# A change to a kernel

A Trainium2 kernel in Tile. Each change is traced through the code before it is run; then its result is given, and at the end why.

## The reference

~~~python
import numpy as np
import jax
import jax.numpy as jnp
def _softmax(x, axis=-1):
    return jax.nn.softmax(x, axis=axis)
def _gelu(x):
    return jax.nn.gelu(x, approximate=True)
def _silu(x):
    return jax.nn.silu(x)
def _sigmoid(x):
    return jax.nn.sigmoid(x)
def _layernorm(x, axis=-1, eps=1e-5):
    m = jnp.mean(x, axis=axis, keepdims=True)
    v = jnp.var(x, axis=axis, keepdims=True)
    return (x - m) / jnp.sqrt(v + eps)
def _scatter_add(tgt, idx, src, axis=0):
    return tgt.at[idx].add(src)
def _segment_sum(src, seg, n):
    return jax.ops.segment_sum(src, seg, n)
kernel_name = 'mk_adj_resnorm_d2_adj_256_068f74'
def setup_inputs(seed: int = 0):
    np.random.seed(seed)
    _w = jnp.asarray
    def _rec_inputs():
        import jax
        import jax.numpy as jnp
        _gk = jax.random.key(seed)
        x = -0.0005207 + 1.001 * jax.random.normal(jax.random.fold_in(_gk, 1), (2708, 256), jnp.float32)
        _w = (1.0 + jnp.arange(2708, dtype=jnp.float32)) ** -0.5
        _w = _w / _w.mean()
        _pij = jnp.clip(0.00590842 * _w[:, None] * _w[None, :], 0.0, 1.0)
        _a = jax.random.uniform(jax.random.fold_in(_gk, 2), (2708, 2708)) < _pij
        _a = jnp.logical_or(_a, jnp.eye(2708, dtype=bool))
        _af = _a.astype(jnp.float32)
        _af = _af * jax.random.uniform(jax.random.fold_in(_gk, 3), (2708, 2708), jnp.float32, 0.05, 1)
        adj = _af
        return x, adj
    x, adj = _rec_inputs()
    def _L0_gnn_setup():
        import jax, jax.numpy as jnp
        import numpy as np
        D_IN = 256
        D_ATTN = 64
        STEPS = 2
        TOP_P = 0.9
        TAU = 1.0
        LN_EPS = 1e-05
        N_NODES = 8192
        def _top_p_attention(X, W1, W2, W3):
            q = X @ W1.T @ W2.T
            k = X @ W3.T
            logits = q @ k.T / TAU
            probs = jax.nn.softmax(logits, axis=-1)
            idx = jnp.argsort(-probs, axis=-1)
            sp = jnp.take_along_axis(probs, idx, axis=-1)
            cs = jnp.cumsum(sp, axis=-1)
            keep_sorted = cs - sp < TOP_P
            rows = jnp.arange(probs.shape[0])[:, None]
            mask = jnp.zeros(probs.shape, dtype=bool).at[rows, idx].set(keep_sorted)
            A = probs * mask
            return A / jnp.maximum(A.sum(-1, keepdims=True), 1e-12)
        key = jax.random.key(seed)
        ks = jax.random.split(key, 8)
        N, d, da, steps = (N_NODES, D_IN, D_ATTN, STEPS)
        X = jax.random.normal(ks[0], (N, d), dtype=jnp.float32)
        S = jax.random.uniform(ks[1], (N, N), dtype=jnp.float32)
        W1 = jax.random.normal(ks[2], (da, d), dtype=jnp.float32) / np.sqrt(d)
        W2 = jax.random.normal(ks[3], (da, da), dtype=jnp.float32) / np.sqrt(da)
        W3 = jax.random.normal(ks[4], (da, d), dtype=jnp.float32) / np.sqrt(d)
        U1 = jax.random.normal(ks[5], (steps, d, d), dtype=jnp.float32) / np.sqrt(d)
        U2 = jax.random.normal(ks[6], (steps, d, d), dtype=jnp.float32) / np.sqrt(d)
        ln_g = jnp.ones((d,), dtype=jnp.float32)
        ln_b = jnp.zeros((d,), dtype=jnp.float32)
        return {'X': X, 'S': S, 'W1': W1, 'W2': W2, 'W3': W3, 'U1': U1, 'U2': U2, 'ln_g': ln_g, 'ln_b': ln_b}
    _L0_gnn_all = _L0_gnn_setup()
    _L0_gnn_in = {k: v for k, v in _L0_gnn_all.items() if k in ('W1', 'W2', 'W3', 'U1', 'U2', 'ln_g', 'ln_b', )}
    del _L0_gnn_all
    def _L1_gnn_setup():
        import jax, jax.numpy as jnp
        import numpy as np
        N = 4096
        IN_F = 256
        OUT_F = 64
        H = 4
        NEG_SLOPE = 0.2
        key = jax.random.key(seed)
        k1, k2, k3, k4 = jax.random.split(key, 4)
        x = jax.random.normal(k1, (N, IN_F), dtype=jnp.float32)
        adj = jax.random.randint(k2, (N, N), 0, 2).astype(jnp.float32)
        limW = float(np.sqrt(6.0 / (IN_F + OUT_F)))
        W = jax.random.uniform(k3, (H, IN_F, OUT_F), minval=-limW, maxval=limW, dtype=jnp.float32)
        lima = float(np.sqrt(6.0 / (2 * OUT_F + 1)))
        a = jax.random.uniform(k4, (H, 2 * OUT_F, 1), minval=-lima, maxval=lima, dtype=jnp.float32)
        return {'x': x, 'adj': adj, 'W': W, 'a': a}
    _L1_gnn_all = _L1_gnn_setup()
    _L1_gnn_in = {k: v for k, v in _L1_gnn_all.items() if k in ('W', 'a', )}
    del _L1_gnn_all
    return {
        "x": x,
        "adj": adj,
        "L0_gnn_W1": _L0_gnn_in["W1"],
        "L0_gnn_W2": _L0_gnn_in["W2"],
        "L0_gnn_W3": _L0_gnn_in["W3"],
        "L0_gnn_U1": _L0_gnn_in["U1"],
        "L0_gnn_U2": _L0_gnn_in["U2"],
        "L0_gnn_ln_g": _L0_gnn_in["ln_g"],
        "L0_gnn_ln_b": _L0_gnn_in["ln_b"],
        "L1_gnn_W": _L1_gnn_in["W"],
        "L1_gnn_a": _L1_gnn_in["a"],
    }
def reference(x, adj, L0_gnn_W1, L0_gnn_W2, L0_gnn_W3, L0_gnn_U1, L0_gnn_U2, L0_gnn_ln_g, L0_gnn_ln_b, L1_gnn_W, L1_gnn_a):
    import jax
    import jax.numpy as jnp
    def _L0_gnn_ref(X, S, W1, W2, W3, U1, U2, ln_g, ln_b):
        import jax, jax.numpy as jnp
        import numpy as np
        D_IN = 256
        D_ATTN = 64
        STEPS = 2
        TOP_P = 0.9
        TAU = 1.0
        LN_EPS = 1e-05
        N_NODES = 8192
        def _top_p_attention(X, W1, W2, W3):
            q = X @ W1.T @ W2.T
            k = X @ W3.T
            logits = q @ k.T / TAU
            probs = jax.nn.softmax(logits, axis=-1)
            idx = jnp.argsort(-probs, axis=-1)
            sp = jnp.take_along_axis(probs, idx, axis=-1)
            cs = jnp.cumsum(sp, axis=-1)
            keep_sorted = cs - sp < TOP_P
            rows = jnp.arange(probs.shape[0])[:, None]
            mask = jnp.zeros(probs.shape, dtype=bool).at[rows, idx].set(keep_sorted)
            A = probs * mask
            return A / jnp.maximum(A.sum(-1, keepdims=True), 1e-12)
        N = X.shape[0]
        R = S + jnp.eye(N, dtype=X.dtype)
        R = R / R.sum(-1, keepdims=True)
        Z = jnp.zeros_like(X)
        Xf = X
        Xa = X
        for n in range(STEPS):
            A = _top_p_attention(Xa, W1, W2, W3)
            Xf = R @ Xf
            Xa = A @ Xa
            Z = Z + Xf @ U1[n].T + Xa @ U2[n].T
        h = X + Z
        mu = h.mean(-1, keepdims=True)
        var = jnp.mean((h - mu) ** 2, axis=-1, keepdims=True)
        return (h - mu) / jnp.sqrt(var + LN_EPS) * ln_g + ln_b
    def _L1_gnn_ref(x, adj, W, a):
        import jax, jax.numpy as jnp
        import numpy as np
        N = 4096
        IN_F = 256
        OUT_F = 64
        H = 4
        NEG_SLOPE = 0.2
        n = x.shape[0]
        h, _, fo = W.shape
        Wh = jnp.einsum('nd,hdo->nho', x, W)
        a_src = a[:, :fo, 0]
        a_dst = a[:, fo:, 0]
        s_i = jnp.einsum('nho,ho->nh', Wh, a_src)
        s_j = jnp.einsum('nho,ho->nh', Wh, a_dst)
        e = jax.nn.leaky_relu(s_i[:, None, :] + s_j[None, :, :], NEG_SLOPE)
        idx = jnp.arange(n)
        adj_sl = adj.at[idx, idx].set(1.0)
        mask = (adj_sl != 0)[:, :, None]
        e_masked = jnp.where(mask, e, -jnp.inf)
        attention = jax.nn.softmax(e_masked, axis=1)
        h_prime = jnp.einsum('ijh,jho->iho', attention, Wh)
        return h_prime.reshape(n, h * fo)
    x = _layernorm(x + _L0_gnn_ref(x, adj, L0_gnn_W1, L0_gnn_W2, L0_gnn_W3, L0_gnn_U1, L0_gnn_U2, L0_gnn_ln_g, L0_gnn_ln_b), axis=-1)
    x = _layernorm(x + _L1_gnn_ref(x, adj, L1_gnn_W, L1_gnn_a), axis=-1)
    return x
~~~

## The kernel

This version passes the check below. Parts that the changes do not touch are left out, as marked.

~~~python
from contextlib import ExitStack
import concourse.bass as bass
import concourse.tile as tile
from concourse import mybir
from concourse.masks import make_identity
from concourse._compat import with_exitstack
F32 = mybir.dt.float32
BF16 = mybir.dt.bfloat16
I32 = mybir.dt.int32
AF = mybir.ActivationFunctionType
ALU = mybir.AluOpType
AX = mybir.AxisListType
PSUM = bass.MemoryType.PSUM
P = 128
TOP_P = 0.9
LN_EPS = 1e-5
NEG_SLOPE = 0.2
CHUNK = 512
# ... lines 19 to 46 left out
):
    nc = tc.nc
    N, D = x.shape
    DA = w1T.shape[1]
    STEPS = u1T.shape[0]
    H, _, FO = gat_w.shape
    DC = D // P
    NT = (N + P - 1) // P
    rows = [P] * 16 + [110] * 6
    assert sum(rows) == N and len(rows) == NT
    off = [sum(rows[:t]) for t in range(NT + 1)]
    chunks = [(c, min(CHUNK, N - c)) for c in range(0, N, CHUNK)]
    HT = NT // 2
    groups = []
    for t in range(NT):
        if groups and len(groups[-1]) < 4 and rows[groups[-1][0]] == rows[t]:
            groups[-1].append(t)
        else:
            groups.append([t])
    assert STEPS == 2 and DC == 2 and DA == 64 and H * FO == D
    const = ctx.enter_context(tc.tile_pool(name="const", bufs=1))
    small = ctx.enter_context(tc.tile_pool(name="small", bufs=4))
    def by_tile(dst, src, nt0=0, nt1=NT):
        t = nt0
        while t < nt1:
# ... lines 72 to 74 left out
            nc.sync.dma_start(
                dst[: rows[t], t - nt0 : u - nt0, :],
                src[off[t] : off[u]].rearrange("(t p) d -> p t d", p=rows[t]),
            )
            t = u
    xe = const.tile([P, NT, D + 1], F32, name="xe")
    nc.gpsimd.memset(xe[:, :, D : D + 1], 1.0)
# ... lines 82 to 89 stand in the diff
    kept = ctx.enter_context(tc.tile_pool(name="kept", bufs=1, space=bass.MemoryType.DRAM))
    vd = [kept.tile([P, D], F32, name=f"v_{t}") for t in range(NT)]
    bad = const.tile([1, 1], I32, name="bad")
    g_sb = const.tile([P, D], F32, name="g_sb")
    b_sb = const.tile([P, D], F32, name="b_sb")
    nc.scalar.dma_start(g_sb, ln_g.partition_broadcast(P))
    nc.scalar.dma_start(b_sb, ln_b.partition_broadcast(P))
    LATE = 4
    x_late = const.tile([P, LATE, D], F32, name="x_late")
    engines = {nc.tensor.engine, nc.scalar.engine, nc.vector.engine, nc.gpsimd.engine}
    def load_x(dst):
        step = 4
        for t0 in range(0, NT, step):
            by_tile(dst[:, t0:, 0:D], x, t0, min(t0 + step, NT))
    def layernorm(dst, src, m):
        st = small.tile([P, 6], F32, name="ln_st")
# ... lines 106 to 119 stand in the diff
            nc.tensor.transpose(tp[:, c, :m], xe[:m, t, c * P : (c + 1) * P], ident[:m, :m])
        xT = pool.tile([P, DC, P], F32, name="xT")
        nc.scalar.copy(xT[:, :, :m], tp[:, 0:DC, :m])
        yield
        wp = room().rearrange("p a b -> p (a b)")
        for c in range(DC):
            nc.tensor.matmul(
                wp[:m, : D + 2 * H], xT[:, c, :m], wx[:, c, :],
                start=(c == 0), stop=(c == DC - 1),
            )
        nc.scalar.activation(sb[:m, t, :], wp[:m, D : D + H], AF.Exp)
        nc.scalar.activation(tj[:m, t, :], wp[:m, D : D + H], AF.Exp, scale=NEG_SLOPE - 1.0)
        nc.scalar.copy(s_src[:m, t, :], wp[:m, D + H : D + 2 * H])
        vt = pool.tile([P, D], F32, name="cs")
        for h in range(H):
            cols = slice(h * FO, (h + 1) * FO)
# ... lines 136 to 165 stand in the diff
    assert all(rows[t] == rows[span[0]] for span in spans for t in span)
    shared = [
        kept.tile([len(span) * H, rows[span[0]]], F32, name=f"shared{g}")
        for g, span in enumerate(spans)
    ]
    line = const.tile([GT * H, P], F32, name="line")
    def share(g, tr):
        span, m = spans[g], rows[spans[g][0]]
        k = len(span) * H
        nc.tensor.transpose(
            tr[:k, 0, :m],
            s_src[:m, span[0] : span[-1] + 1, :].rearrange("p t h -> p (t h)"), ident[:m, :m],
# ... lines 178 to 180 left out
    def spread(g, r):
        lines = shared[g].rearrange("(t h) m -> h t m", h=H)
# ... lines 183 to 189 left out
    def room(pool):
        return [
            pool.tile([P, N], F32, name="e")[:, : 2 * GW].rearrange("p (h i) -> p h i", h=2)
            for _ in range(2)
        ]
    def turned(e, m, n, pool, ps, copy):
        grp = groups[n]
        tr = ps.tile([P, 4, P], F32, name="tr")
        for q, t in enumerate(grp):
            nc.tensor.transpose(
                tr[: rows[t], q, :m], e[:m, off[t] : off[t + 1]], ident[:m, :m]
# ... lines 201 to 216 left out
    def general_layer0():
        with ExitStack() as l0:
            rowp = l0.enter_context(tc.tile_pool(name="rowp", bufs=2))
            w0 = l0.enter_context(tc.tile_pool(name="w0", bufs=1))
            w1_sb = w0.tile([P, DC, DA], F32, name="w1_sb")
            w3_sb = w0.tile([P, DC, DA], F32, name="w3_sb")
            w2_sb = w0.tile([P, DA], F32, name="w2_sb")
            u_sb = w0.tile([P, STEPS, 2, DC, D], F32, name="u_sb")
# ... lines 225 to 233 left out
            halves = w0.tile([P, NB], F32, name="halves")
            for k in range(NB):
                nc.gpsimd.memset(halves[:, k : k + 1], 2.0 ** (-k))
            keep = l0.enter_context(tc.tile_pool(name="keep", bufs=1))
            ep = l0.enter_context(tc.tile_pool(name="ep", bufs=2))
            wk = l0.enter_context(tc.tile_pool(name="wk", bufs=1))
            tpp = l0.enter_context(tc.tile_pool(name="tpp", bufs=4))
            adjp = l0.enter_context(tc.tile_pool(name="adjp", bufs=2))
            ps_lg = l0.enter_context(tc.tile_pool(name="ps_lg", bufs=2, space=PSUM))
            ps_tr = l0.enter_context(tc.tile_pool(name="ps_tr", bufs=2, space=PSUM))
            ps_ac = l0.enter_context(tc.tile_pool(name="ps_ac", bufs=2, space=PSUM))
            ps_sm = l0.enter_context(tc.tile_pool(name="ps_sm", bufs=2, space=PSUM))
            qT = keep.tile([P, N], F32, name="qT")
            kT = keep.tile([P, N], F32, name="kT")
            xf1 = keep.tile([P, NT, D], F32, name="xf1")
            xa1 = keep.tile([P, NT, D], F32, name="xa1")
            rinv = keep.tile([P, NT], F32, name="rinv")
            def project(s, t, src):
# ... lines 252 to 254 left out
                for c in range(DC):
                    nc.tensor.transpose(tp[:, c, :m], src[:m, c * P : (c + 1) * P], ident[:m, :m])
                xT = rowp.tile([P, DC, P], F32, name="xT")
                nc.scalar.copy(xT[:, :, :m], tp[:, :, :m])
                pj = ps_sm.tile([P, 3, P], F32, name="sm")
                for n, w in enumerate((w1_sb, w3_sb)):
                    for c in range(DC):
                        nc.tensor.matmul(
                            pj[lo:hi, n, :m], w[:, c, :], xT[:, c, :m],
# ... lines 264 to 290 left out
            def top_p(t, e, tau):
# ... lines 292 to 303 left out
                for k, j in enumerate(jumps):
# ... lines 305 to 310 left out
                    nc.vector.scalar_tensor_tensor(
                        cand[:m], hit[:m], down, cand[:m], op0=ALU.add, op1=ALU.mult
                    )
                bits = small.tile([P, NB], F32, name="bits")
                nc.vector.tensor_scalar(bits[:m], halves[:m], cand[:m], None, op0=ALU.mult)
                nc.vector.tensor_add(cand[:m], cand[:m], bits[:m, 1:2])
                for k in range(1, NB):
# ... lines 318 to 323 left out
                    nc.vector.scalar_tensor_tensor(
                        cand[:m], hit[:m], bits[:m, low : low + 1], cand[:m],
                        op0=ALU.subtract, op1=ALU.add,
# ... lines 327 to 332 left out
                same = wk.tile([P, N], BF16, name="same")
                n_same = small.tile([P, 1], F32, name="n_same")
                nc.vector.tensor_scalar(
                    same[:m], e[:m], theta[:m], None,
                    op0=ALU.is_equal, op1=ALU.add, accum_out=n_same[:m],
                )
                ntheta = small.tile([P, 1], F32, name="ntheta")
                nc.vector.tensor_scalar(ntheta[:m], theta[:m], -1.0, None, op0=ALU.mult)
                rth = small.tile([P, 1], F32, name="rth")
                nc.vector.reciprocal(rth[:m], theta[:m])
                above = small.tile([P, 1], F32, name="above")
                nc.vector.scalar_tensor_tensor(
                    above[:m], n_same[:m], ntheta[:m], mass[:m], op0=ALU.mult, op1=ALU.add
                )
                need = small.tile([P, 1], F32, name="need")
                nc.vector.tensor_sub(need[:m], tau[:m], above[:m])
                nc.vector.tensor_mul(need[:m], need[:m], rth[:m])
                nc.vector.tensor_scalar(need[:m], need[:m], 0.5, 1.0, op0=ALU.max, op1=ALU.add)
                count = wk.tile([P, N], F32, name="scr")
                nc.vector.tensor_tensor_scan(
                    count[:m], same[:m], same[:m], 0.0, op0=ALU.add, op1=ALU.max
# ... lines 354 to 357 left out
                nc.vector.scalar_tensor_tensor(
                    e[:m], same[:m], ntheta[:m], e[:m],
                    op0=ALU.mult, op1=ALU.add, accum_out=mass[:m],
                )
                rden = small.tile([P, 1], F32, name="rden")
                nc.vector.reciprocal(rden[:m], mass[:m])
                return rden
            def attend(t, e, rden, cur, dst):
                m = rows[t]
                ac = ps_ac.tile([P, CHUNK], F32, name="ac")
                def turn_next(n):
                    return turned(e, m, n, tpp, ps_tr, nc.scalar.copy) if n < len(groups) else None
                weigh(ac[:m, :D], turn_next(0), m, lambda j: cur[: rows[j], j, 0:D], turn_next)
                nc.scalar.activation(dst, ac[:m, :D], AF.Copy, scale=rden[:m])
            def walk(s, t, dst):
                m = rows[t]
                blk = adjp.tile([P, NT, P], F32, name="blk")
                by_tile(blk[:, :, :m], adjT[:, off[t] : off[t + 1]])
# ... lines 376 to 382 left out
                r = rinv[:m, t : t + 1]
                if s == 0:
                    rsum = small.tile([P, 1], F32, name="rsum")
                    nc.vector.tensor_scalar(rsum[:m], ac[:m, D : D + 1], 1.0, None, op0=ALU.add)
                    nc.vector.reciprocal(r, rsum[:m])
                own = rowp.tile([P, D], F32, name="own")
                nc.vector.tensor_add(own[:m], ac[:m, :D], cur[:m, t, 0:D])
                nc.vector.tensor_scalar(dst, own[:m], r, None, op0=ALU.mult)
            def finish(t, xf2, xa2):
                m = rows[t]
                terms = (xf1[:m, t, :], xa1[:m, t, :], xf2[:m], xa2[:m])
                yT = rowp.tile([P, STEPS * 2 * DC, P], F32, name="yT")
                for n in range(STEPS):
                    tp = ps_sm.tile([P, 2 * DC, P], F32, name="sm")
                    for k in range(2):
                        for c in range(DC):
                            nc.tensor.transpose(
                                tp[:, k * DC + c, :m],
                                terms[2 * n + k][:, c * P : (c + 1) * P], ident[:m, :m],
# ... lines 402 to 406 left out
                    nc.tensor.matmul(
                        zp[:m, :D], yT[:, n, :m], us[:, n, :],
                        start=(n == 0), stop=(n == STEPS * 2 * DC - 1),
                    )
                xt = xe[:m, t, 0:D]
                hh = rowp.tile([P, D], F32, name="hh")
                nc.vector.tensor_add(hh[:m], zp[:m, :D], xt)
                layernorm(hh[:m], hh[:m], m)
                nc.vector.tensor_mul(hh[:m], hh[:m], g_sb[:m])
                nc.vector.tensor_add(hh[:m], hh[:m], b_sb[:m])
                nc.vector.tensor_add(hh[:m], hh[:m], xt)
                layernorm(xt, hh[:m], m)
            for t in range(NT):
                project(0, t, xe[:, t, 0:D])
            for s in range(STEPS):
                cur = xe if s == 0 else xa1
                ahead = scores(s, 0)
                for t in range(NT):
                    m = rows[t]
# ... lines 426 to 430 left out
                    else:
                        xf = rowp.tile([P, D], F32, name="xf2")
                        xa = rowp.tile([P, D], F32, name="xa2")
# ... lines 434 to 438 left out
                    else:
                        finish(t, xf, xa)
            for t in range(NT):
                for _ in sources(t, rowp, lambda: ps_tr.tile([P, 4, P], F32, name="tr")):
# ... lines 443 to 453 stand in the diff
            l0.enter_context(tc.tile_pool(name=name, bufs=bufs, space=PSUM))
            for name, bufs in (("ps_lg", 2), ("ps_wk", 1), ("ps_at", 1), ("ps_tr", 2))
        )
        HN = N // 2
# ... lines 458 to 461 left out
        u_sb = w0.tile([P, 2, DC, STEPS, D], F32, name="u_sb")
        wkqk = w0.tile([P, DC, 3, DA], F32, name="wkqk")
        tmp = heldp.tile([P, D], F32, name="xa1")
        w1_raw = tmp[:, 0:P].rearrange("p (c e) -> p c e", c=DC)
        w2_sb = tmp[:DA, P : P + DA]
        w1_sb = heldp.tile([P, D], F32, name="xa1")[:DA].rearrange("p (c d) -> p c d", c=DC)
# ... lines 468 to 471 left out
        xm = keep.tile([P, NT, D], F32, name="xm")
# ... lines 473 to 476 left out
        def constant(name, value, width=1, pool=w0):
# ... lines 478 to 484 left out
        ones = constant("ones", 1.0, 1, const)
        place = w0.tile([P, 8], F32, name="place")
        for k in range(8):
            nc.gpsimd.memset(place[:, k : k + 1], float(k))
        facts = [
            [
                constant(f"fact{s}{k}", v, NT, const)
                for k, v in enumerate((1.0, 1.0, 0.0, float(sorted_[s]), 0.0))
            ]
            for s in range(STEPS)
        ]
        wants = const.tile([P, NT, SEGS], F32, name="wants")
# ... lines 497 to 510 stand in the diff
        nc.vector.tensor_copy(w1_sb, tr[:DA, 0:DC, :])
        for c in range(DC):
            tr = ps_tr.tile([P, 4, P], F32, name="tr")
            nc.tensor.matmul(
# ... lines 515 to 517 left out
        def project(s, c0, w, pj, xT, copy_q, copy_k):
            for lo, hi, h in ((c0, min(c0 + w, HN), 0), (max(c0, HN), c0 + w, 1)):
# ... lines 520 to 523 left out
                for c in range(DC):
                    nc.tensor.matmul(
                        pj[:, at], wkqk[:, c, h : h + 2].rearrange("p h e -> p (h e)"),
                        xT[:, c, at], start=(c == 0), stop=(c == DC - 1),
                    )
                copy_k(kT[s][here, lo - h * HN : hi - h * HN], pj[here, at])
                copy_q(qT[there, lo:hi], pj[there, at])
                nc.gpsimd.dma_start(qT[here, lo:hi], qT[there, lo:hi])
        def turn(src, m, tp, copy, xT=None):
            if xT is None:
                xT = rowp.tile([P, DC, P], F32, name="xT")
            for c in range(DC):
                nc.tensor.transpose(
                    tp[:, c, :m], src[:m, c * P : (c + 1) * P], ident[:m, :m]
# ... lines 538 to 540 left out
        def scores(s, t):
            m = rows[t]
            cols = slice(off[t], off[t + 1])
            e = ep.tile([P, N], F32, name="e")
            halves = e.rearrange("p (h n) -> p h n", h=2)
            zp = small.tile([P, 3], F32, name="zp")
            for n, (c0, w) in enumerate(pieces):
                lg = ps_lg.tile([P, 2, CHUNK], F32, name="lg")
                for h in range(2):
                    part = slice(h * DA, (h + 1) * DA)
                    nc.tensor.matmul(
                        lg[:m, h, :w], qT[part, cols], kT[s][part, c0 : c0 + w],
# ... lines 553 to 558 left out
                if n == 1:
                    yield
# ... lines 561 to 566 left out
        def new(name, m):
            return small.tile([P, 1], F32, name=name)[:m]
        def tally(t, e, rth, func, name):
            m = rows[t]
            acc = new(name, m)
            junk = wk.tile([P, HN], F32, name="junk").bitcast(BF16)
# ... lines 573 to 576 left out
        def survey(t, e, z, tau):
# ... lines 578 to 580 left out
            nc.gpsimd.tensor_scalar(
                y, y, LN2 / 2.0 ** 23, -127.0 * LN2, op0=ALU.mult, op1=ALU.add
            )
            nc.gpsimd.tensor_scalar(
                slope, y, -GUESS[2], -GUESS[1], op0=ALU.mult, op1=ALU.add
            )
            yield
# ... lines 588 to 590 left out
            nc.gpsimd.tensor_scalar(pos, sign, 0.5, N / 2 + 0.5, op0=ALU.mult, op1=ALU.add)
            nc.gpsimd.tensor_tensor(pos, pos, minus1[:m], op=ALU.pow)
            nc.gpsimd.tensor_mul(kept, tau, rth)
            yield
            over = tally(t, e, rth, AF.Relu, "over")
            yield
            nc.gpsimd.tensor_sub(kept, kept, over)
            nc.gpsimd.tensor_scalar(g, kept, -STEP[0], STEP[1], op0=ALU.mult, op1=ALU.add)
            nc.gpsimd.tensor_mul(g, g, pos)
            nc.gpsimd.tensor_scalar(g, g, 1.0 + STEP[0], STEP[3], op0=ALU.add, op1=ALU.min)
            nc.gpsimd.tensor_scalar(g, g, STEP[2], None, op0=ALU.max)
            nc.gpsimd.tensor_tensor(g, g, power[:m], op=ALU.pow)
            nc.gpsimd.tensor_mul(rth1, rth, g)
            sign = tally(t, e, rth1, AF.Sign, "sign")
            yield
            over = tally(t, e, rth1, AF.Relu, "over")
            yield
            return rth1, sign, over
        def bound(t, e, z, tau, rth, sign, over):
# ... lines 610 to 625 left out
            low, rest = new("low", m), new("rest", m)
# ... lines 627 to 642 left out
        def settle(s, t, e, cand, tau):
            m = rows[t]
            want = sorted_[s]
            _, nxt, most, above, left = (f[:m, t : t + 1] for f in facts[s])
            nc.vector.tensor_reduce(most, cand[:, :, 7], axis=AX.X, op=ALU.max)
            flat = cand.rearrange("p n k -> p (n k)")
# ... lines 649 to 706 left out
        def search(s, t):
            e, z, tau = yield from scores(s, t)
            if s:
                seen = yield from survey(t, e, z, tau)
                src, rest = bound(t, e, z, tau, *seen)
            else:
                src, rest = e, tau
# ... lines 714 to 717 left out
        def walks():
            queue = [
# ... lines 720 to 722 left out
            def load(s, t, j0, j1):
                m = rows[t]
                blk = adjp.tile([P, NT - HT, P], F32, name="blk")
                by_tile(blk[:, :, :m], adjT[:, off[t] : off[t + 1]], j0, j1)
                return blk
            ahead = load(*queue[0])
            for n, (s, t, j0, j1) in enumerate(queue):
                m = rows[t]
                cur, w = (xe, D + 1) if s == 0 else (xm, D)
                while s and unfinished:
                    yield True
                blk = ahead
                if n + 1 < len(queue):
                    ahead = load(*queue[n + 1])
                if j0 == 0:
                    ac = ps_wk.tile([P, CHUNK], F32, name="walk")
                    if s and t >= NT - LATE:
                        ca = x_late[:, t - NT + LATE, :]
                    else:
                        ca = finp.tile([P, D], F32, name="ca", bufs=4)
                    if s:
                        cb = finp.tile([P, D], F32, name="cb")
                        nc.sync.dma_start(ca[:m], x[off[t] : off[t + 1], :])
                        nc.sync.dma_start(cb[:m], c2[t][:m])
                        if t in c3:
                            assert t in stored
                            held[t] = finp.tile([P, D], F32, name="cc")
                            nc.sync.dma_start(held[t][:m], c3[t][:m])
                    else:
                        nc.sync.dma_start(ca[:m], c1[t][:m])
                for j in range(j0, j1):
# ... lines 754 to 757 left out
                    if j == NT - 1:
                        doing.append(after_walk0(t, ac, ca) if s == 0 else finish(t, ac, ca, cb))
                        next(doing[-1])
                    yield j == NT - 1
        def after_walk0(t, ac, ca):
            m = rows[t]
            unfinished.add(t)
            r = rinv[:m, t : t + 1]
            xf = rowp.tile([P, D + 1], F32, name="xf")
            nc.vector.tensor_add(xf[:m], ac[:m, : D + 1], xe[:m, t, :])
            nc.vector.reciprocal(r, xf[:m, D : D + 1])
            yield
            nc.gpsimd.tensor_scalar(xf[:m, :D], xf[:m, :D], r, None, op0=ALU.mult)
            nc.gpsimd.tensor_add(xm[:m, t, :], xf[:m, :D], ca[:m])
            unfinished.remove(t)
        pair = []
        def after_attention0(t, xa):
            m = rows[t]
            yield
            if t % 2 == 0:
                pair[:] = [rowp.tile([P, DC, 2 * P], F32, name="xT2", bufs=1)]
# ... lines 779 to 782 left out
            yield
            if t % 2:
                pj = ps_tr.tile([P, 4, P], F32, name="tr").rearrange("p a b -> p (a b)")
                project(1, off[t - 1], 2 * m, pj, both, nc.scalar.copy, nc.scalar.copy)
                yield
            terms2(t, xT)
        def terms1(t, xT):
# ... lines 790 to 796 left out
            cs = rowp.tile([P, D], F32, name="cs")
# ... lines 798 to 800 left out
        def terms2(t, xT):
# ... lines 802 to 808 left out
            cs = rowp.tile([P, D], F32, name="cs")
            nc.scalar.copy(cs[:m], cy[:m, 0:D])
            nc.scalar.copy(ba[:m, t, :], cy[:m, D : 2 * D])
            nc.gpsimd.dma_start(c2[t][:m], cs[:m])
        def finish(t, ac, ca, cb):
            m = rows[t]
            xt = xe[:m, t, 0:D]
            xw = rowp.tile([P, D], F32, name="xw")[:m]
            nc.vector.tensor_add(xw, ac[:m, :D], xm[:m, t, :])
            yield
            nc.scalar.activation(xw, xw, AF.Copy, scale=rinv[:m, t : t + 1])
            while t not in held:
                yield
# ... lines 822 to 827 stand in the diff
                yield from sources(t, rowp, lambda: ps_tr.tile([P, 4, P], F32, name="tr"))
        going, doing, unfinished, stored = [], [], set(), set()
        ready, held = {}, {}
        stream = walks()
        owed = [0]
        def advance(parts):
            for g in list(parts):
                if next(g, parts) is parts:
                    parts.remove(g)
        def slot(spend, begin=None):
            advance(going)
            if begin and begin[1] < NT:
                going.append(search(*begin))
# ... lines 841 to 848 left out
        def step(s, cur, spend):
            first = None
            for t in range(NT):
# ... lines 852 to 856 left out
                if s and t == NT - 1:
                    ahead.extend(room(ep))
                    spread(0, ahead)
                def between(n):
                    last = n == len(groups) - 1
                    if last:
                        xa = heldp.tile([P, D], F32, name="xa1")
                        nc.scalar.activation(xa[:m], ac[:m, :D], AF.Copy, scale=rden)
                        if s and t in c3:
                            nc.gpsimd.dma_start(c3[t][:m], xa[:m])
                            stored.add(t)
                        elif s:
                            held[t] = xa
                        else:
                            doing.append(after_attention0(t, xa))
                    slot(spend[n], (s, t + 3) if n == len(groups) - 2 else None)
                def turn_next(n):
# ... lines 874 to 876 left out
                    return turned(ready[u][0], rows[u], n % len(groups), tpp, ps_tr, nc.scalar.copy)
                first = weigh(
                    ac[:m, :D], first or turn_next(0), m,
# ... lines 880 to 882 left out
        def layer1_weights():
            tmp = wk.tile([P, N], F32, name="scr")
            wg = tmp[:, 0 : DC * D].rearrange("p (c h o) -> p c h o", c=DC, h=H)
            ga = tmp[:, DC * D : DC * D + 2 * D].rearrange("p (h o) -> p h o", h=H)
            pr = tmp[:, DC * D + 2 * D : DC * D + 3 * D].rearrange("p (h o) -> p h o", h=H)
# ... lines 888 to 895 left out
            for c in range(DC):
                nc.gpsimd.tensor_copy(wx[:, c, 0:D], wg[:, c].rearrange("p h o -> p (h o)"))
                for k in range(2):
                    lo = FO * (1 - k)
                    nc.vector.tensor_mul(pr, wg[:, c], ga[:, :, lo : lo + FO])
                    nc.vector.tensor_reduce(
                        wx[:, c, D + k * H : D + (k + 1) * H], pr, axis=AX.X, op=ALU.add
                    )
        x_turned = ba.rearrange("p t d -> p (t d)")[:, : DC * N].rearrange(
            "p (c n) -> p c n", c=DC
        )
        for grp in groups:
            k = rows[grp[0]]
            w, c0 = k * len(grp), off[grp[0]]
            tp = ps_lg.tile([P, 2, CHUNK], F32, name="lg")
            for c in range(DC):
                for q, t in enumerate(grp):
                    nc.tensor.transpose(
                        tp[:, c, q * k : (q + 1) * k], xm[:k, t, c * P : (c + 1) * P],
                        ident[:k, :k],
# ... lines 916 to 919 left out
            pj = ps_lg.tile([P, 2, CHUNK], F32, name="lg")[:, 0]
            project(0, c0, w, pj, xT, nc.scalar.copy, nc.vector.tensor_copy)
        with tc.manual_schedule(engines=engines):
            for n in range(10):
                slot(0, (0, n // 4) if n in (0, 4, 9) else None)
                for t in range(n * NT // 10, (n + 1) * NT // 10):
                    terms1(t, x_turned[:, :, off[t] : off[t + 1]])
# ... lines 927 to 932 left out
                    slot(SPEND_BETWEEN, None if n else (1, t))
                    if (t, n) == (2, 2):
                        break
            step(1, ba, SPEND_1)
# ... lines 937 to 943 stand in the diff
                ok, more = good[:, s, :], small.tile([P, NT], F32, name="more")
                nc.vector.tensor_tensor(ok, most, nxt, op=ALU.is_le)
                nc.vector.scalar_tensor_tensor(
# ... lines 947 to 957 stand in the diff
                    nc.vector.tensor_mul(more, more, above)
# ... lines 959 to 964 stand in the diff
                else:
                    nc.vector.tensor_add(more, above, left)
# ... lines 967 to 972 stand in the diff
                nc.vector.scalar_tensor_tensor(
                    ok, z, Z_HIGH, ok, op0=ALU.is_lt, op1=ALU.mult
                )
            total = small.tile([P, 1], F32, name="total")
# ... lines 977 to 983 stand in the diff
        l0.close()
# ... lines 985 to 999 stand in the diff
        def neighbours(g, j):
            k = rows[j]
            i0, i1 = off[spans[g][0]], off[spans[g][-1] + 1]
            bar = adjp.tile([P, NT - HT, P], F32, name="blk")
# ... lines 1004 to 1014 stand in the diff
            cols = slice(off[t] - off[spans[g][0]], off[t + 1] - off[spans[g][0]])
            for q in range(2):
                nc.tensor.transpose(u[:m, q, :], val[:, q, cols], ident)
            nc.tensor.transpose(u[:m, 2, :], den[:, cols], ident)
            rden = small.tile([P, H], F32, name="rden")
            nc.vector.reciprocal(
                rden[:m], u[:m, 2, :].rearrange("p (h o) -> p h o", h=H)[:, :, 0]
# ... lines 1022 to 1028 stand in the diff
            else:
                for h in range(H):
                    nc.scalar.activation(
                        res[:m, h, :], sums[:, h, :], AF.Copy, scale=rden[:m, h : h + 1]
                    )
            yield
# ... lines 1035 to 1054 stand in the diff
            spread(0, r)
        order = [
            (g, n, j) for g in range(len(spans))
            for n, j in enumerate(range(NT) if g else first)
        ]
        cuts = []
        for span in spans:
            gw = off[span[-1] + 1] - off[span[0]]
            cuts.append([(c, min(CHUNK, gw - c)) for c in range(0, gw, CHUNK)])
        targets, masks, probs, acc = {0: r}, {}, {}, {}
        def mask(n):
            if n < len(order):
                g, _, j = order[n]
                if g == 0:
                    nc.sync.dma_start(
                        v[j][: rows[j]].rearrange("p h o -> p (h o)"), vd[j][: rows[j]]
                    )
                masks[n] = neighbours(g, j)
        def weights(n):
# ... lines 1074 to 1080 stand in the diff
                        pt[:k, :gw], targets[g][h // 2][:k, h % 2, :gw], tj[:k, j, h : h + 1],
                        bar, op0=ALU.max, op1=ALU.mult,
                    )
        def values(n, heads):
            g, at, j = order[n]
            k, at = rows[j], dict(start=(at == 0), stop=(at == NT - 1), skip_group_check=True)
            for c, (c0, w) in enumerate(cuts[g]):
                for h in heads:
                    q = h % 2
                    nc.tensor.matmul(
                        acc[h // 2][c][q * FO : (q + 1) * FO, :w],
                        v[j][:k, h, :], probs[n][h][:k, c0 : c0 + w], **at,
                    )
        def denominators(n):
            g, at, j = order[n]
            k, at = rows[j], dict(start=(at == 0), stop=(at == NT - 1), skip_group_check=True)
            for c, (c0, w) in enumerate(cuts[g]):
                for h in range(H):
                    nc.tensor.matmul(
                        acc[2][c][h * 32 : (h + 1) * 32, :w],
                        sb[:k, j, h : h + 1].to_broadcast([k, 32]),
                        probs[n][h][:k, c0 : c0 + w], **at,
                    )
# ... lines 1104 to 1111 stand in the diff
        weights(0)
# ... lines 1113 to 1119 stand in the diff
                if next(part, running) is running:
                    running.remove(part)
            if rest and i >= 2 and i % 2 == 0:
                running.append(settle(*rest.pop(0)[:4], aux(), False))
                next(running[-1])
            if i == NT // 2 and g + 1 < len(spans):
                share(g + 1, aux())
                if g % 2:
                    targets[g + 1] = room(ep)
                else:
                    targets[g + 1] = [rp.tile([P, 2, GW], F32, name=f"r{q}") for q in range(2)]
                spread(g + 1, targets[g + 1])
            if i == 0:
                acc = [
                    [ps_v.tile([P, CHUNK], F32, name=f"acc{k}_{c}") for c in range(len(cuts[g]))]
# ... lines 1135 to 1137 left out
            last = i == NT - 1
            if last:
                val = pp.tile([P, 2, GW], F32, name="val")
                den = pp.tile([P, GW], F32, name="den")
            for k in range(2):
                values(n, (2 * k, 2 * k + 1))
                if last:
                    for c, (c0, w) in enumerate(cuts[g]):
                        copy = nc.scalar.copy if c == 0 else nc.vector.tensor_copy
                        copy(val[:, k, c0 : c0 + w], acc[k][c][:, :w])
            denominators(n)
            if last:
# ... lines 1150 to 1159 stand in the diff
                if next(part, running) is running:
                    running.remove(part)
            if rest:
                u = homes.pop(0).rearrange("p (h m) -> p h m", h=H) if homes else aux()
                running.append(settle(*rest.pop(0), u, True))
                next(running[-1])
        l1.close()
    with ExitStack() as both:
        adjp = both.enter_context(tc.tile_pool(name="adjp", bufs=3))
        ep = both.enter_context(tc.tile_pool(name="ep", bufs=3))
# ... lines 1170 to 1173 left out
    with tc.If(flag > 0):
        general_layer0()
        with ExitStack() as again:
            adjp = again.enter_context(tc.tile_pool(name="adjp", bufs=3))
            ep = again.enter_context(tc.tile_pool(name="ep", bufs=3))
# ... lines 1179 to 1194 left out
def kernel(**inputs):
# ... lines 1196 to 1198 left out
    from concourse import mybir as _mybir
    from concourse.bass_utils import run_bass_kernel_spmd as _run
    nc = _bacc.Bacc("TRN2", target_bir_lowering=False, num_devices=1)
    arrays, args = {}, []
    for name, source, order in _ARGS:
# ... lines 1204 to 1206 left out
        args.append(
            nc.dram_tensor(
# ... lines 1209 to 1213 left out
    args.append(nc.dram_tensor("out_0_dram", shape, dt, kind="ExternalOutput").ap())
# ... lines 1215 to 1218 left out
~~~

## The check

Each version is built for the chip and then run in the instruction-level simulator with its race detector on. The run must end, and the outputs must be finite and agree with the reference within bounds. A version can fail by a data race, a semaphore race, a deadlock, NaN or inf, wrong values, a read of memory that it has not written, or a refusal by the build. The simulator fills memory that was never written with NaN and refuses most reads of bytes that still belong to an earlier tile. Tile gives a tile its slot at its first write; tiles of one tag take their slots in the order in which the code first writes them, while other ready work may be reordered; a deadlock over slots is found when the kernel is built.

## Change 1, to the kernel above

~~~diff
--- before.py
+++ after.py
@@ -82,8 +82,6 @@
     wx = const.tile([P, DC, D + 2 * H], F32, name="wx")
     ident = const.tile([P, P], F32, name="ident")
     make_identity(nc, ident)
-    offdiag = const.tile([P, P], F32, name="offdiag")
-    nc.vector.tensor_scalar(offdiag, ident, -1.0, 1.0, op0=ALU.mult, op1=ALU.add)
     minus_half = const.tile([P, 1], F32, name="minus_half")
     nc.gpsimd.memset(minus_half, -0.5)
     sb, tj, s_src = (const.tile([P, NT, H], F32, name=k) for k in ("sb", "tj", "s_src"))
@@ -106,14 +104,14 @@
         nc.vector.bn_stats(st[:m], src)
         mv = small.tile([P, 2], F32, name="ln_mv")
         nc.vector.bn_aggr(mv[:m], st[:m])
-        ve = small.tile([P, 1], F32, name="ln_ve")
-        nc.gpsimd.tensor_scalar(ve[:m], mv[:m, 1:2], LN_EPS, None, op0=ALU.add)
         rs = small.tile([P, 1], F32, name="ln_rs")
-        nc.gpsimd.tensor_tensor(rs[:m], ve[:m], minus_half[:m], op=ALU.pow)
+        nc.vector.tensor_scalar(
+            rs[:m], mv[:m, 1:2], LN_EPS, -0.5, op0=ALU.add, op1=ALU.mult
+        )
         nc.vector.tensor_scalar(
             dst, src, mv[:m, 0:1], rs[:m], op0=ALU.subtract, op1=ALU.mult
         )
-    def sources(t, pool, room):
+    def sources(t, pool, room, queue=nc.sync):
         m = rows[t]
         tp = room()
         for c in range(DC):
@@ -136,30 +134,17 @@
             nc.scalar.activation(
                 vt[:m, cols], wp[:m, cols], AF.Copy, scale=sb[:m, t, h : h + 1]
             )
-        nc.sync.dma_start(vd[t][:m], vt[:m])
+        queue.dma_start(vd[t][:m], vt[:m])
     def norms(t, xt):
         m = rows[t]
         hh = xe[:m, t, 0:D]
-        for last in range(2):
-            st = small.tile([P, 6], F32, name="ln_st")[:m]
-            mv = small.tile([P, 2], F32, name="ln_mv")[:m]
-            nc.vector.bn_stats(st, hh)
-            nc.vector.bn_aggr(mv, st)
-            yield
-            ve = small.tile([P, 1], F32, name="ln_ve")[:m]
-            rs = small.tile([P, 1], F32, name="ln_rs")[:m]
-            nc.gpsimd.tensor_scalar(ve, mv[:, 1:2], LN_EPS, None, op0=ALU.add)
-            nc.gpsimd.tensor_tensor(rs, ve, minus_half[:m], op=ALU.pow)
-            yield
-            nc.vector.tensor_scalar(
-                hh, hh, mv[:, 0:1], rs, op0=ALU.subtract, op1=ALU.mult
-            )
-            yield
-            if not last:
-                nc.gpsimd.tensor_mul(hh, hh, g_sb[:m])
-                nc.gpsimd.tensor_add(hh, hh, b_sb[:m])
-                nc.gpsimd.tensor_add(hh, hh, xt[:m])
-                yield
+        layernorm(hh, hh, m)
+        nc.gpsimd.tensor_mul(hh, hh, g_sb[:m])
+        nc.gpsimd.tensor_add(hh, hh, xt[:m])
+        yield
+        yield
+        layernorm(hh, hh, m)
+        yield
     GT = 8
     spans = [list(range(g, min(g + GT, NT))) for g in range(0, NT, GT)]
     GW = GT * rows[0]
@@ -443,11 +428,11 @@
                     pass
     def fast_layer0(ep, adjp):
         l0 = ExitStack()
-        heldp, finp, rowp, w0, keep, sortp, tpp, wk = (
+        heldp, finp, rowp, w0, keep, tpp, sortp, keepb, wk = (
             l0.enter_context(tc.tile_pool(name=name, bufs=bufs))
             for name, bufs in (
                 ("heldp", HELD), ("finp", 2), ("rowp", 2), ("w0", 1), ("keep", 1),
-                ("sortp", 1), ("tpp", 3), ("wk", 1),
+                ("tpp", 3), ("sortp", 1), ("keepb", 1), ("wk", 1),
             )
         )
         ps_lg, ps_wk, ps_at, ps_tr = (
@@ -497,14 +482,14 @@
         haves = const.tile([P, NT, SEGS], F32, name="haves")
         nc.gpsimd.memset(wants, 0.0)
         nc.gpsimd.memset(haves, 0.0)
-        ba = keep.tile([P, NT, D], F32, name="ba")
-        rinv = keep.tile([P, NT], F32, name="rinv")
+        ba = keepb.tile([P, NT, D], F32, name="ba")
         qT = keep.tile([P, N], F32, name="qT")
         dram = l0.enter_context(tc.tile_pool(name="dram", bufs=1, space=bass.MemoryType.DRAM))
         c1 = [dram.tile([P, D], F32, name=f"c1_{t}") for t in range(NT)]
         c2 = [dram.tile([P, D], F32, name=f"c2_{t}") for t in range(NT)]
         c3 = {t: dram.tile([P, D], F32, name=f"c3_{t}") for t in range(NT - WAITING)}
         kT = [wk.tile([P, HN], F32, name="junk"), keep.tile([P, HN], F32, name="kT1")]
+        rinv = keep.tile([P, NT], F32, name="rinv")
         tr = ps_tr.tile([P, 4, P], F32, name="tr")
         for c in range(DC):
             nc.tensor.transpose(tr[:DA, c, :], w1_raw[:, c, :], ident)
@@ -822,6 +807,7 @@
             nc.gpsimd.tensor_add(xt, ca[:m], cb[:m])
             nc.gpsimd.tensor_add(xt, xt, xw)
             nc.gpsimd.tensor_add(xt, xt, held.pop(t)[:m])
+            nc.gpsimd.tensor_add(ca[:m], ca[:m], b_sb[:m])
             if t < NT - LATE:
                 yield
                 yield from norms(t, ca)
@@ -937,7 +923,7 @@
             owed[0] = 0
             while doing:
                 slot(NT)
-        def verdict(pt):
+        def verdict(room):
             good = small.tile([P, 2, NT], F32, name="good")
             for s, r in enumerate(sorted_):
                 z, nxt, most, above, left = facts[s]
@@ -947,11 +933,13 @@
                     ok, nxt, 0.0, ok, op0=ALU.is_gt, op1=ALU.mult
                 )
                 if s:
+                    yield
                     nc.vector.tensor_tensor(wants, wants, haves, op=ALU.min)
                     nc.vector.tensor_reduce(more, wants, axis=AX.X, op=ALU.max)
                     nc.vector.scalar_tensor_tensor(
                         ok, more, 8.0, ok, op0=ALU.is_le, op1=ALU.mult
                     )
+                    yield
                     nc.vector.tensor_tensor(more, most, nxt, op=ALU.is_equal)
                     nc.vector.tensor_add(above, above, left)
                     nc.vector.tensor_scalar(above, above, float(r), None, op0=ALU.is_lt)
@@ -959,6 +947,7 @@
                     nc.vector.scalar_tensor_tensor(
                         ok, more, 0.0, ok, op0=ALU.is_equal, op1=ALU.mult
                     )
+                    yield
                     nc.vector.scalar_tensor_tensor(
                         ok, left, float(r), ok, op0=ALU.is_lt, op1=ALU.mult
                     )
@@ -967,6 +956,7 @@
                     nc.vector.scalar_tensor_tensor(
                         ok, more, float(r), ok, op0=ALU.is_equal, op1=ALU.mult
                     )
+                yield
                 nc.vector.scalar_tensor_tensor(
                     ok, z, Z_LOW, ok, op0=ALU.is_gt, op1=ALU.mult
                 )
@@ -977,7 +967,10 @@
             nc.vector.tensor_reduce(
                 total, good.rearrange("p s t -> p (s t)"), axis=AX.X, op=ALU.add
             )
+            yield
+            pt = room()[0:1, 0, 0:1]
             nc.tensor.matmul(pt, total, ones, start=True, stop=True)
+            yield
             nc.vector.tensor_scalar(
                 bad, pt, -1.0, float(2 * NT * P), op0=ALU.mult, op1=ALU.add
             )
@@ -985,15 +978,16 @@
         return ahead, verdict
     def layer1(ep, adjp, r=None, verdict=None):
         l1 = ExitStack()
-        pp, rp, pj, keep = (
+        pp, pj, keep, rp = (
             l1.enter_context(tc.tile_pool(name=name, bufs=bufs))
-            for name, bufs in (("pp", 2), ("rp", 1), ("pj", 2), ("keep1", 1))
+            for name, bufs in (("pp", 2), ("pj", 1), ("keep1", 1), ("rp", 1))
         )
+        DEEP = 2
         ps_u = l1.enter_context(tc.tile_pool(name="ps_u", bufs=2, space=PSUM))
         ps_v = l1.enter_context(tc.tile_pool(name="ps_v", bufs=1, space=PSUM))
         first = list(range(GT, NT - LATE)) + list(range(GT)) + list(range(NT - LATE, NT))
         v = {}
-        for t in reversed(first):
+        for t in first:
             v[t] = keep.tile([P, H, FO], F32, name=f"v{t}")
         def aux():
             return ps_u.tile([P, H, P], F32, name="aux")
@@ -1004,11 +998,10 @@
             bar = bar.rearrange("p t d -> p (t d)")[:k, : i1 - i0]
             nc.sync.dma_start(bar, adjT[off[j] : off[j + 1], i0:i1])
             nc.scalar.activation(bar, bar, AF.Sign)
+            nc.scalar.activation(bar, bar, AF.Square)
             if j in spans[g]:
                 own = bar[:, off[j] - i0 : off[j + 1] - i0]
-                nc.gpsimd.tensor_mul(own, own, offdiag[:k, :k])
-                nc.gpsimd.tensor_add(own, own, ident[:k, :k])
-            nc.scalar.activation(bar, bar, AF.Square)
+                nc.vector.tensor_tensor(own, own, ident[:k, :k], op=ALU.max)
             return bar
         def settle(g, t, val, den, u, last):
             m = rows[t]
@@ -1022,7 +1015,7 @@
             )
             res = pp.tile([P, H, FO], F32, name="res", bufs=3)
             sums = u[:m, 0:2, :].rearrange("p q (h o) -> p (q h) o", h=2)
-            if last:
+            if last and t % 2:
                 nc.vector.tensor_tensor(
                     res[:m], sums, rden[:m].unsqueeze(2).to_broadcast([m, H, FO]), op=ALU.mult
                 )
@@ -1035,20 +1028,13 @@
             flat = res[:m].rearrange("p h o -> p (h o)")
             nc.gpsimd.tensor_add(flat, flat, xe[:m, t, 0:D])
             yield
-            st = small.tile([P, 6], F32, name="ln_st")[:m]
-            mv = small.tile([P, 2], F32, name="ln_mv")[:m]
-            nc.vector.bn_stats(st, flat)
-            nc.vector.bn_aggr(mv, st)
-            ve = small.tile([P, 1], F32, name="ln_ve")[:m]
-            rs = small.tile([P, 1], F32, name="ln_rs")[:m]
-            nc.gpsimd.tensor_scalar(ve, mv[:, 1:2], LN_EPS, None, op0=ALU.add)
-            nc.gpsimd.tensor_tensor(rs, ve, minus_half[:m], op=ALU.pow)
-            yield
             o = pp.tile([P, D], F32, name="o")[:m]
-            nc.vector.tensor_scalar(
-                o, flat, mv[:, 0:1], rs, op0=ALU.subtract, op1=ALU.mult
-            )
-            nc.sync.dma_start(out[off[t] : off[t + 1], :], o)
+            layernorm(o, flat, m)
+            if last:
+                nc.sync.dma_start(out[off[t] : off[t + 1], :], o)
+                return
+            yield
+            nc.scalar.dma_start(out[off[t] : off[t + 1], :], o)
         if r is None:
             share(0, aux())
             r = room(ep)
@@ -1074,7 +1060,7 @@
             if n < len(order):
                 g, _, j = order[n]
                 k, gw = rows[j], off[spans[g][-1] + 1] - off[spans[g][0]]
-                probs[n] = [pj.tile([P, GW], F32, name=f"pt{h}") for h in range(H)]
+                probs[n] = [pj.tile([P, GW], F32, name=f"pt{h}_{n % DEEP}") for h in range(H)]
                 bar = masks.pop(n)
                 for h, pt in enumerate(probs[n]):
                     nc.vector.scalar_tensor_tensor(
@@ -1104,8 +1090,10 @@
             del probs[n]
         def prepared(t):
             yield from norms(t, x_late[:, t - NT + LATE, :])
-            yield from sources(t, pp, aux)
+            yield from sources(t, pp, aux, nc.scalar)
         late = [prepared(t) for t in range(NT - LATE, NT)] if verdict else []
+        if verdict:
+            late.append(verdict(aux))
         rest, running = [], []
         mask(0)
         mask(1)
@@ -1113,7 +1101,7 @@
         for n, (g, i, j) in enumerate(order):
             span = spans[g]
             mask(n + 2)
-            for part in late[: n + 1]:
+            for part in late[:1]:
                 if next(part, late) is late:
                     late.remove(part)
             for part in list(running):
@@ -1150,10 +1138,9 @@
                 for c, (c0, w) in enumerate(cuts[g]):
                     copy = nc.scalar.copy if c == 0 else nc.vector.tensor_copy
                     copy(den[:, c0 : c0 + w], acc[2][c][:, :w])
-                assert not rest and not late
+                assert not rest
                 rest = [(g, t, val, den) for t in span]
-            if verdict and (g, i) == (1, 3 * NT // 4 + 1):
-                verdict(aux()[0:1, 0, 0:1])
+        assert not late
         homes = [ps_v.tile([P, CHUNK], F32, name=f"acc{k}_{c}") for k in range(2) for c in range(2)]
         while rest or running:
             for part in list(running):
~~~

### Trace

1. The hunks in order.
 - `offdiag` (constant tile, 512 bytes per partition) is removed.
 - `layernorm`: the GpSimd add and `pow` become one Vector `tensor_scalar` with `op0=ALU.add, op1=ALU.mult` and constants `LN_EPS, -0.5`. The tile `ln_ve` goes.
 - `sources` takes a `queue` for the store into `vd[t]`.
 - `norms` calls `layernorm` twice, leaves out `b_sb`, and has three yields in place of seven.
 - `fast_layer0`: pool order changes, `ba` moves to `keepb`, `rinv` is allocated later.
 - `finish` adds `b_sb` into `ca`.
 - `verdict` becomes a generator and takes its PSUM tile from `room()`.
 - `layer1`: pool order changes; `pj` has one buffer, with names by `n % DEEP`; `v` tiles are created in a new order.
 - `neighbours`: the diagonal is set by a Vector `max` after `Square`.
 - `settle`: a parity test, `layernorm`, and two output queues.
 - `prepared` stores on the scalar queue; `late` gains the verdict, and the loop runs `late[:1]` in place of `late[: n + 1]`.
 - `assert not late` moves behind the loop, and the old verdict call goes.

2. `offdiag`: does a printed reader remain? Its only printed use was `nc.gpsimd.tensor_mul(own, own, offdiag[:k, :k])`, removed in the same diff. After `Sign` and `Square`, `bar` holds 0 or 1, and `max` with `ident` gives 1 on the diagonal. That is the reference's self-loop. Both operands are SBUF tensors starting at partition 0, so the quadrant hazard does not arise. Closed.

3. `layernorm`: what does `rs` hold? For a variance of 4 it was 4.00001 to the power -0.5, about 0.5. Now it is 4.00001 times -0.5, about -2. The next instruction computes `(src - mean) * rs`, so the result has the wrong sign and scale. In `settle`, `layernorm(o, flat, m)` is followed directly by the store into `out`, so no later normalisation restores it. This is a certain wrong value if the run reaches the comparison.

4. Could this scale produce an overflow in the `Exp` of `sources`? The scores depend on row variances that the printed lines do not bound tightly. With a variance near 2 or 3 the second normalised row has a spread of a few units, and exponents stay well below fp32's limit. An overflow for an outlying row is possible but not shown.

5. The bias: does moving it change the sum? `finish` first uses `ca` in `nc.gpsimd.tensor_add(xt, ca[:m], cb[:m])` and only afterwards adds `b_sb` into `ca`. `norms` receives either that `ca` or the `x_late` slice, which is the same memory for t of 18 and above. So `hh*g + (x+b)` is the old sum. Closed by the placement of the added line behind the use of `ca`.

6. Pools: `pj` formerly held four names with two buffers, eight slots of `GW`. Now it has eight names with one buffer, also eight slots. `probs[n]` and `probs[n+2]` share names as they shared slots before. `ba` and `rinv` keep their sizes. No SBUF growth appears, and `ln_ve` and `offdiag` are saved.

7. The schedule of `late`: when is each late `vd[t]` written? `NT` is 22, `GT` is 8, `LATE` is 4. `late` begins with `prepared(18)` to `prepared(21)` and then holds the verdict. Each trip advances only `late[:1]`.
 The yields of one `prepared` are: two together after the first normalisation, one after the second, and one in `sources` after the copy into `xT`. That makes four. Calls 1 to 4 return at a yield, and call 5 runs the matmuls, the activations and `queue.dma_start(vd[t][:m], vt[:m])`, then ends and removes the generator.
 Hence five trips per tile: tile 18 uses n = 0 to 4, with its store at n = 4; tile 19 stores at n = 9; tile 20 at n = 14; tile 21 at n = 19.

8. When is each of them read? `first` is 8 to 17, then 0 to 7, then 18 to 21, so `first[18]` is 18 and `first[21]` is 21. `mask(0)` and `mask(1)` come before the loop, and trip n calls `mask(n + 2)`. For g of 0, `mask` issues the DMA from `vd[j][: rows[j]]` into `v[j]`.
 - j = 18 is read at n = 16, after the store at n = 4.
 - j = 19 is read at n = 17, after n = 9.
 - j = 20 is read at n = 18, after n = 14.
 - j = 21 is read at n = 19, the trip of its store.
 In trip 19, which comes first? The body reads `mask(n + 2)` and then `for part in late[:1]:`. The load of `vd[21]` therefore precedes its store by a few lines.

9. Does anything write `vd[21]` earlier? `finish` in the fast layer runs `sources` only under `if t < NT - LATE`, that is for t below 18. `general_layer0` also runs `sources`, but inside the later `tc.If(flag > 0)`. No priming call of `late` stands between its creation and the loop; `weights(0)` concerns order 0. In the old loop `late[: n + 1]` started tile 21 at n = 3, and its nine calls ended at n = 11, well before trip 19. So the new serial loop brings the fault.

10. Could dependency tracking repair the order? Dependencies follow the traced accesses: the read comes first, so the later store waits for the read, and nothing makes the read wait. At this read `vd[21]` has had no write. The fault holds on every schedule. If it were let through, NaN would enter `v[21]` and the accumulators.

11. `sb` and `tj` for tile 21 are written in the same call at n = 19. Their use in `weights(21)` depends on a call whose position is left out; `weights(0)` standing before the loop suggests one trip ahead, at n = 20. The `vd[21]` fault does not rest on it.

12. The verdict: five yields inside the two steps (one for s = 0, four for s = 1) and two behind them make eight calls, trips 20 to 27 of 66. `assert not late` after the loop holds. `room()[0:1, 0, 0:1]` is a one-element PSUM output written by one matmul and read by Vector one trip later. Two `aux` buffers exist, and another `aux` tile may come between, but the first remains live until its read.

13. The output queues: even and odd `settle` calls use separate row ranges of `out`, so no overlap arises between the sync and scalar stores.

14. Ranking. The read of `vd[21]` before its only preceding candidate write is certain and is met at the build or in trip 19. The multiplied `rs` would give wrong values, but only at the final comparison. The forecast is a failure by a read of memory not yet written, with NaN or wrong values as the alternative ways of being reported.

Verdict before the run: it reads memory that it has not written, or goes out of bounds (chance of passing: 2 in 100).

### Result

The version produced NaN or inf.

~~~text
NonfiniteError: dt.float32@tr_10275_set+256:[[512, 110], [1, 4]]_acted has 1 nonfinite elements, 0.22727272727272727%
~~~

## Trying a fix

Step 3's multiplied `rs` is the fault, through step 4's overflow: offset 256, 110 rows by 4 columns of `tr` match `wp[:m, D : D + H]` entering `Exp`; 1/440 is 0.22727%. `pow` restores the norm. Steps 7 to 10's early `vd[21]` read is mended too.

~~~diff
--- before.py
+++ after.py
@@ -107,5 +107,5 @@
         rs = small.tile([P, 1], F32, name="ln_rs")
         nc.vector.tensor_scalar(
-            rs[:m], mv[:m, 1:2], LN_EPS, -0.5, op0=ALU.add, op1=ALU.mult
+            rs[:m], mv[:m, 1:2], LN_EPS, -0.5, op0=ALU.add, op1=ALU.pow
         )
         nc.vector.tensor_scalar(
@@ -1101,8 +1101,8 @@
         for n, (g, i, j) in enumerate(order):
             span = spans[g]
-            mask(n + 2)
             for part in late[:1]:
                 if next(part, late) is late:
                     late.remove(part)
+            mask(n + 2)
             for part in list(running):
                 if next(part, running) is running:
~~~

With `pow`, `rs` is the inverse standard deviation at every call of `layernorm`, so the scores stay small again. Advancing `late` before `mask(n + 2)` puts the store of `vd[21]` ahead of its load within trip 19; the other three stores are trips earlier. `mask` takes no `aux` tile, so the swap adds no slot pressure. The remaining risks are the Vector engine's `pow` with an immediate exponent, and the reordered pools. Chance of passing: 86 in 100.

The patched version was refused by the build.

~~~text
DOES NOT COMPILE: (TensorScalarPtr: I-6819)Source Kernel "kernel:"File "kernel.py",line 108 [INTERNAL_ERROR] [NCC_IXCG864] ISA check failed
 6# 0x000055D2136AD59B in bin/walrus_driver
[cut]
~~~

### A second try, on top of the first

The run shows that the patch fell short: the build stopped, so neither the NaN nor the `vd[21]` order was tested. The message is cut, but it names `TensorScalarPtr` and line 108 of the kernel file, with the code NCC_IXCG864, "ISA check failed". Counted in the patched version, `layernorm` starts at line 102, so `st` is 103 and the Vector `tensor_scalar` that fills `rs` is 108. Only its second operation had been changed, from `mult` to `pow`; `mult` in that place had built. The Vector form of `pow` is therefore what is refused. A repair has to supply the same power in a form that the build accepts: GpSimd's `tensor_tensor` with `minus_half`, which the passing kernel used. The addition of `LN_EPS` stays on Vector, as the change wanted, and `layernorm` is the only place that needs it.

~~~diff
--- before.py
+++ after.py
@@ -107,6 +107,7 @@
         rs = small.tile([P, 1], F32, name="ln_rs")
         nc.vector.tensor_scalar(
-            rs[:m], mv[:m, 1:2], LN_EPS, -0.5, op0=ALU.add, op1=ALU.pow
+            rs[:m], mv[:m, 1:2], LN_EPS, None, op0=ALU.add
         )
+        nc.gpsimd.tensor_tensor(rs[:m], rs[:m], minus_half[:m], op=ALU.pow)
         nc.vector.tensor_scalar(
             dst, src, mv[:m, 0:1], rs[:m], op0=ALU.subtract, op1=ALU.mult
~~~

Both instructions have forms that the passing kernel built, and `pos` there is already raised to a power in place, so the refusal should go and `rs` be the inverse deviation. Tile orders Vector, GpSimd and Vector through `rs`; no slot is added, and all three stand together in code order, so no cycle of waits arises. The swapped `mask` and `late` lines remain untested, which is the main risk. Chance of passing: 85 in 100.

The patched version passed the check.

The run confirms that the NaN is gone and that the build takes the power on GpSimd. The patch cures the fault; it gives up the single Vector instruction for `rs`. It also moves the `late` work ahead of the loads that `mask(n + 2)` issues, in every trip of layer 1. That swap was never run alone, so it is not proven as a cure for `vd[21]`. The patched version was not run on a chip.

## Why change 1 failed

A normalisation has to multiply by the inverse deviation. With `op1=ALU.mult` a row of variance v leaves with spread 0.5·v^1.5, which exceeds 1 above a variance of about 1.6, and `norms` applies it twice. fp32 `Exp` overflows above about 88.7 and nothing bounds its argument here; before the change only the `pow` kept the scores small. The arithmetic decides, from the code: a chip would compute wrong norms too (not run).

The trace in hindsight. The forecast before the run put the unwritten read of `vd[21]` first, though step 3 had found the true cause. Step 4's "a spread of a few units" rested on guessed variances: at variance 3 the first norm already gives about 2.6, and ignoring correlation the second about 11. Its "exponents stay well below fp32's limit" did not hold in the run.

Step 14 is false in "met at the build or in trip 19" and in "would give wrong values, but only at the final comparison": the failing version built, and its run stopped at a `tr` tile, likely before layer 1. The `vd[21]` recount of steps 7 to 10 holds, but no run met that fault, and in the patched version the store comes before its load in the code. Step 11 rested on left-out lines, and it is false on `sb`: `weights` reads only `tj`, while `denominators` reads `sb`. Step 13 names the wrong split: `last`, not the parity of t, picks the output queue, and parity only picks the engine of the scaling; its conclusion holds because each t has its own rows of `out`.

To carry over. When a power in a normalisation becomes a multiply, carry the wrong scale through both norms into any unguarded `Exp` and compare it with fp32's limit before ranking it as a mere value error.
